# A change to a kernel

A Trainium2 kernel in Tile. Each change is traced through the code before it is run; then its result is given, and at the end why.

## The inputs

The reference program's inputs, by name, type and shape:

~~~text
x: float32 [16, 384, 16, 16]
L0_conv_qk_w: float32 [768, 384]
L0_conv_alpha: float32 [1, 12, 1, 1]
L0_conv_beta: float32 [1, 12, 1, 1]
L0_conv_gamma: float32 [1, 12, 1, 1]
L1_conv_dw_w: float32 [384, 1, 7, 7]
L1_conv_dw_b: float32 [384]
L1_conv_ln_g: float32 [384]
L1_conv_ln_b: float32 [384]
L1_conv_w1: float32 [384, 1536]
L1_conv_b1: float32 [1536]
L1_conv_grn_g: float32 [1536]
L1_conv_grn_b: float32 [1536]
L1_conv_w2: float32 [1536, 384]
L1_conv_b2: float32 [384]
L2_conv_fusion_w: float32 [384, 768]
L2_conv_fusion_b: float32 [384]
L2_conv_ln_w: float32 [384]
L2_conv_ln_b: float32 [384]
L3_conv_bn1_w: float32 [384]
L3_conv_bn1_b: float32 [384]
L3_conv_bn1_m: float32 [384]
L3_conv_bn1_v: float32 [384]
L3_conv_cw1: float32 [384, 384]
L3_conv_cb1: float32 [384]
L3_conv_dw: float32 [384, 1, 3, 3]
L3_conv_db: float32 [384]
L3_conv_bn2_w: float32 [384]
L3_conv_bn2_b: float32 [384]
L3_conv_bn2_m: float32 [384]
L3_conv_bn2_v: float32 [384]
L3_conv_cw2: float32 [384, 384]
L3_conv_cb2: float32 [384]
L3_conv_qkv_w: float32 [1152, 384]
L3_conv_proj_w: float32 [384, 384]
L3_conv_proj_b: float32 [384]
L3_conv_ln_w: float32 [384]
L3_conv_ln_b: float32 [384]
L3_conv_mlp_w1: float32 [384, 1536]
L3_conv_mlp_b1: float32 [1536]
L3_conv_mlp_w2: float32 [1536, 384]
L3_conv_mlp_b2: float32 [384]
~~~

## The kernel

This version passes the check below. Parts that the changes do not touch are left out, as marked.

~~~python
from contextlib import ExitStack
import concourse.bass as bass
import concourse.tile as tile
from concourse import mybir
from concourse.bass import ts
from concourse.masks import make_identity
from concourse._compat import with_exitstack
F32 = mybir.dt.float32
AF = mybir.ActivationFunctionType
ALU = mybir.AluOpType
AX = mybir.AxisListType
PSUM = bass.MemoryType.PSUM
P = 128
C = 384
NC = C // P
NB = 2
NF = 8
HW = 16
S = HW * HW
N = NF * S
HD = 32
NPAIR = C // (2 * HD)
FF = 4 * C
NFC = FF // P
BLK = 512
NBLK = N // BLK
NIP = NBLK
NQC = N // P
ADDS = ((4, 4, 4, 4), (4, 4, 4, 4))
XB, YB, SB = 12, 2, 22
TB = BLK // P
RB = 2 * HW
HD3 = 48
MOST = 1e18
NJ = 4
PJ = 2 * HD3
NZ = PJ + 2
_VECS = [
    ("alpha", 1), ("beta", 1), ("gamma", 1),
    ("L1_dw_w", 49), ("L1_dw_b", 1), ("L1_ln_g", 1), ("L1_ln_b", 1), ("L1_b2", 1),
    ("L2_fusion_b", 1), ("L2_ln_w", 1), ("L2_ln_b", 1),
    ("L3_bn1_w", 1), ("L3_bn1_b", 1), ("L3_bn1_m", 1), ("L3_bn1_v", 1), ("L3_cb1", 1),
# ... lines 43 to 46 left out
_WIDE = ["L1_b1", "L1_grn_g", "L1_grn_b", "L3_mlp_b1"]
_COL, _NCOL = {}, 0
# ... lines 49 to 54 left out
class InOrder:
    def __init__(self, tc, engine):
        self.tc, self.engine, self.last = tc, engine, None
    def __getattr__(self, name):
        make = getattr(self.engine, name)
        def pinned(*args, **kw):
            self.last = self.tc.keep_in_program_order(make(*args, **kw))
            return self.last
        return pinned
class Op:
    def __init__(self, engine, length, after=(), takes=(), gives=(), makes=None, lag=0.15, table=None):
        self.engine, self.length, self.after, self.lag = engine, length, after, lag
        self.takes, self.gives, self.makes, self.table = takes, gives, makes, table
        self.ready = None
class Plan:
    def __init__(self, room):
        self.room = {tag: [0.0] * n for tag, n in room.items()}
        self.free_at = {e: 0.0 for e in ("PE", "ACT", "DVE", "SP")}
        self.made, self.table = {}, None
    def start(self, op):
        at = self.free_at.get(op.engine, 0.0)
        for a in op.after:
            a = a if isinstance(a, Op) else self.made.get(a)
            if a is None or a.ready is None:
                return None
            at = max(at, a.ready)
        for tag, n in op.takes:
            free = self.room[tag]
            if len(free) < n:
                return None
            at = max(at, free[n - 1])
        if op.table and op.table != self.table:
            at += 1.3
        return at
    def run(self, op):
        at = self.start(op)
        assert at is not None
        for tag, n in op.takes:
            del self.room[tag][:n]
        if op.engine:
            self.free_at[op.engine] = at + op.length
        op.ready = at + op.length + op.lag
        for tag, n in op.gives:
            self.room[tag] = sorted(self.room[tag] + [op.ready] * n)
        if op.makes:
            self.made[op.makes] = op
        self.table = op.table or self.table
    def level(self):
        at = max(self.free_at.values())
        self.free_at = {e: at for e in self.free_at}
    def step(self, task):
        if task.head is None or self.start(task.head) is None:
            return False
        self.run(task.head)
        task.advance()
        return True
    def all(self, tasks, slack):
        while True:
            starts = []
            for t in tasks:
                at = None if t.head is None else self.start(t.head)
                if at is not None:
                    starts.append((at, t.rank, t))
            if not starts:
                assert all(t.head is None for t in tasks), [t.name for t in tasks if t.head]
                return
            first = min(starts, key=lambda s: s[:2])[0] + slack
            self.step(min((s for s in starts if s[0] <= first), key=lambda s: (s[1], s[0]))[2])
class Task:
    def __init__(self, name, rank, ops):
        self.name, self.rank, self.ops = name, rank, ops
        self.head = next(ops, None)
    def advance(self):
        self.head = next(self.ops, None)
def channel_means(dve, pool, X, cols, b):
    parts = pool.tile([P, NC, NBLK], F32, tag="parts", name=f"parts_{b}")
    gm = pool.tile([P, NC], F32, tag="gm", name=f"gm_{b}")
    def part(n):
        dve.tensor_reduce(parts[:, :, n], X[b][n], AX.X, ALU.add)
    def whole():
        dve.tensor_reduce(gm, parts, AX.X, ALU.add)
        dve.scalar_tensor_tensor(gm, gm, -1.0 / N, cols("gamma"), ALU.mult, ALU.mult)
    return gm, [*(lambda n=n: part(n) for n in range(NBLK)), whole]
def attention_general(tc, X, L0, block, col, cols, ident, first_loads):
    nc = tc.nc
    with ExitStack() as actx:
        wqp = actx.enter_context(tc.tile_pool(name="wqp", bufs=1))
        wqk_sb = wqp.tile([P, NC, 2, C], F32, name="wqk_sb")
        first_loads(wqk_sb)
        vp = actx.enter_context(tc.tile_pool(name="vp", bufs=NQC))
        qkp = actx.enter_context(tc.tile_pool(name="qkp", bufs=2))
        ep = actx.enter_context(tc.tile_pool(name="ep", bufs=2))
        np_ = actx.enter_context(tc.tile_pool(name="np", bufs=4))
        sp = actx.enter_context(tc.tile_pool(name="sp", bufs=2))
        ps1 = actx.enter_context(tc.tile_pool(name="ps1", bufs=2, space=PSUM))
        ps2 = actx.enter_context(tc.tile_pool(name="ps2", bufs=2, space=PSUM))
        psa = actx.enter_context(tc.tile_pool(name="psa", bufs=2, space=PSUM))
        def bank(name):
            return ps1.tile([P, BLK], F32, tag="bank", name=name)
        for b in range(NB):
            V = []
            for t in range(NQC):
                pt = bank(f"vt_{b}_{t}")
                for c in range(NC):
                    nc.tensor.transpose(
                        pt[:, ts(c, P)], X[b][t // TB][:, c, ts(t % TB, P)], ident
                    )
                v = vp.tile([P, NPAIR, 3, HD], F32, tag="v", name=f"v_{b}_{t}")
# ... lines 163 to 173 left out
            for pr in range(NPAIR):
                g, half = pr // 2, pr % 2
                q = qkp.tile([P, N], F32, tag="q", name=f"q_{b}_{pr}")
                k = qkp.tile([P, N], F32, tag="k", name=f"k_{b}_{pr}")
# ... lines 178 to 201 left out
                mx = sp.tile([P, 2 * NQC, NBLK], F32, tag="mx", name=f"mx_{b}_{pr}")
# ... lines 203 to 213 left out
                nm = sp.tile([P, 2 * NQC], F32, tag="nm", name=f"nm_{b}_{pr}")
# ... lines 215 to 217 left out
                nmT = sp.tile([2 * NQC, P], F32, tag="nmT", name=f"nmT_{b}_{pr}")
# ... lines 219 to 226 left out
                for n in range(NBLK):
                    av = psa.tile([P, BLK], F32, tag="av", name=f"av_{b}_{pr}_{n}")
                    for t in range(NQC):
                        st = ps2.tile([P, 2, BLK], F32, tag="st", name=f"st_{b}_{pr}_{n}_{t}")
# ... lines 231 to 239 left out
                        e = ep.tile([P, 2, BLK], F32, tag="e", name=f"e_{b}_{pr}_{n}_{t}")
                        nc.scalar.activation(e, st, AF.Exp)
                        for j in range(2):
                            nc.tensor.matmul(
# ... lines 244 to 246 left out
                                start=(t == 0),
                                stop=(t == NQC - 1),
                            )
                    if half == 0:
                        va[n] = np_.tile([P, BLK], F32, tag="va", name=f"va_{b}_{g}_{n}")
                        dn[n] = np_.tile([P, BLK], F32, tag="dn", name=f"dn_{b}_{g}_{n}")
                    for j in range(2):
                        at = slice(64 * half + HD * j, 64 * half + HD * (j + 1))
                        nc.scalar.copy(va[n][at, :], av[96 * j : 96 * j + HD, :])
                        nc.scalar.copy(dn[n][at, :], av[HD * (j + 1) : HD * (j + 2), :])
                    if half == 1:
                        xg = np_.tile([P, BLK], F32, tag="xg", name=f"xg_{b}_{g}_{n}", bufs=1)
                        nc.scalar.activation(
                            xg,
                            X[b][n][:, g, :],
                            AF.Identity,
                            scale=col("alpha", g),
                            bias=gm[:, g : g + 1],
                        )
                        nc.vector.reciprocal(dn[n], dn[n])
                        nc.vector.tensor_tensor(va[n], va[n], dn[n], ALU.mult)
                        nc.vector.scalar_tensor_tensor(
                            L0[b][n][:, g, :], va[n], col("beta", g), xg, ALU.mult, ALU.add
                        )
def attention(tc, X, L0, block, small, col, cols, ident, ones, load_qk, banks, fill, bound):
    nc = tc.nc
    pe, act, dve = (InOrder(tc, e) for e in (nc.tensor, nc.scalar, nc.vector))
    units = [(b, g) for b in range(NB) for g in range(NC)]
    with ExitStack() as actx:
        pool = lambda name, bufs, **kw: actx.enter_context(tc.tile_pool(name=name, bufs=bufs, **kw))
        wqk_sb = pool("wqp", 1).tile([P, NC, 2, C], F32, name="wqk_sb")
# ... lines 278 to 283 left out
        def bank2(name):
            return pst.tile([P, 2, BLK], F32, tag="st", name=name)
        banks.append(lambda name: bank2(name)[:, 0, :])
        fill(-1)
        def projections(b, g):
            made = {w: [None] * NBLK for w in "qkv"}
            u = b * NC + g
            def qk(j, n):
                w = "qk"[j]
                pp = bank2(f"p{w}_{u}_{n}")
                for c in range(NC):
                    pe.matmul(
                        pp[:, 0, :],
                        wqk_sb[:, c, j, ts(g, P)],
                        X[b][n][:, c, :],
                        start=(c == 0),
                        stop=(c == NC - 1),
                    )
                o = made[w][n] = small(f"{w}_{u}_{n}")
                (act.copy if j == 0 else dve.tensor_copy)(o, pp[:, 0, :])
            def values(n):
                pp = bank2(f"pv_{u}_{n}")
                for t in range(TB):
                    pe.transpose(pp[:, 0, ts(t, P)], X[b][n][:, g, ts(t, P)], ident)
                o = made["v"][n] = small(f"v_{u}_{n}")
                act.copy(o, pp[:, 0, :])
            step = lambda f, *a: lambda: f(*a)
            early = [step(qk, 1, 0), step(qk, 0, 0), step(values, 0)]
            for n in range(1, NBLK):
                early += [step(qk, 1, n), step(values, n)]
            late = [step(qk, 0, n) for n in range(1, NBLK)]
            return made, early, late
        due = {}
        def unit(u, made, gm):
            b, g = units[u]
            q, keys, v = made["q"], made["k"], made["v"]
            adds = ADDS[b]
            acc, sums, rs = {}, {}, {}
            def scores(n, t):
                es = []
                for i in range(2):
                    es.append(ep.tile([P, 2, BLK], F32, tag="e", name=f"e_{u}_{n}_{t}_{i}"))
                sts = [bank2(f"st_{u}_{n}_{t}_{i}") for i in range(2)]
                for h in range(4):
                    rows = slice(HD * h, HD * (h + 1))
                    pe.matmul(
                        sts[h // 2][:, h % 2, :],
                        keys[t // TB][rows, ts(t % TB, P)],
                        q[n][rows, :],
                        start=True,
                        stop=True,
                    )
                for i in range(2):
                    act.activation(es[i], sts[i], AF.Exp, scale=HD**-0.5)
                return es
            def weighted(n, t, es):
                if t == 0:
                    acc["av"] = pacc.tile([P, BLK], F32, tag="av", name=f"av_{u}_{n}")
                for h in range(4):
                    pe.matmul(
                        acc["av"][HD * h : HD * (h + 1), :],
                        v[t // TB][:, (t % TB) * P + HD * h : (t % TB) * P + HD * (h + 1)],
                        es[h // 2][:, h % 2, :],
                        start=(t == 0),
                        stop=(t == NQC - 1),
                    )
                at = t % adds[n]
                for i in range(2):
                    if at == 0:
                        sums[i] = es[i]
                    elif at == 1:
                        s = sp.tile([P, 2, BLK], F32, tag="s", name=f"s_{u}_{n}_{t}_{i}")
                        dve.tensor_tensor(s, sums[i], es[i], ALU.add)
                        sums[i] = s
                    else:
                        dve.tensor_tensor(sums[i], sums[i], es[i], ALU.add)
                k = (u * NBLK + n) * NQC + t
                if at == adds[n] - 1:
                    parts = 1 if t == NQC - 1 else adds[n]
                    for i in range(parts):
                        due.setdefault(k + 2 + i, []).append(
                            lambda i=i, summed=dict(sums): weights(
                                n, t, summed, ts(i, BLK // parts)
                            )
                        )
                for f in due.pop(k, ()):
                    f()
                if t == NQC - 1:
                    va = op.tile([P, BLK], F32, tag="va", name=f"va_{u}_{n}")
                    act.activation(va, acc["av"], AF.Copy, scale=1.0)
                    xg = op.tile([P, BLK], F32, tag="xg", name=f"xg_{u}_{n}")
                    act.activation(
                        xg, X[b][n][:, g, :], AF.Identity, scale=col("alpha", g), bias=gm
                    )
                    due[k + 2].append(lambda: finish(n, va, xg))
                    due.setdefault(k + 5, []).append(lambda: reciprocals(n))
            def weights(n, t, summed, at):
                if t == adds[n] - 1 and at.start == 0:
                    acc["dn"] = pacc.tile([P, BLK], F32, tag="dn", name=f"dn_{u}_{n}")
                for h in range(4):
                    pe.matmul(
                        acc["dn"][HD * h : HD * (h + 1), at],
                        ones[:, :HD],
                        summed[h // 2][:, h % 2, at],
                        start=(t == adds[n] - 1 and at.start == 0),
                        stop=(t == NQC - 1),
                    )
            def finish(n, va, xg):
                if g == 0:
                    L0[b][n] = block(f"l0_{b}_{n}")
                k = u * NBLK + n
                r = op.tile([P, BLK], F32, tag="r", name=f"r_{u}_{n}")
                act.activation(r, acc["dn"], AF.Identity, accum_out=bound[:, 0, k : k + 1])
                dve.reciprocal(r, r)
                rs[n] = r
                dve.tensor_tensor(va, va, r, ALU.mult)
                dve.scalar_tensor_tensor(
                    L0[b][n][:, g, :], va, col("beta", g), xg, ALU.mult, ALU.add
                )
            def reciprocals(n):
                k = u * NBLK + n
                junk = op.tile([P, BLK], F32, tag="junk", name=f"junk_{u}_{n}", bufs=1)
                act.activation(junk, rs.pop(n), AF.Identity, accum_out=bound[:, 1, k : k + 1])
            return scores, weighted
        means = [channel_means(dve, op, X, cols, b) for b in range(NB)]
        for b, (_, steps) in enumerate(means):
            for i, s in enumerate(steps):
                due[b * NC * NBLK * NQC - 36 * b + 3 * i] = [s]
        made, early, late_steps = projections(*units[0])
        for s in early:
            s()
        before = None
        for u, (b, g) in enumerate(units):
            steps = late_steps
            scores, weighted = unit(u, made, means[b][0][:, g : g + 1])
            if u + 1 < len(units):
                made, early, late_steps = projections(*units[u + 1])
                steps = steps + early
            for n in range(NBLK):
                for t in range(NQC):
                    es = scores(n, t)
                    if before:
                        before()
                    before = lambda f=weighted, a=(n, t, es): f(*a)
                    if t % 4 == 0 and steps:
                        steps.pop(0)()
                    fill((u * NBLK + n) * NQC + t)
            assert not steps
        before()
        for k in sorted(due):
            for f in due[k]:
                f()
        banks.pop()
@with_exitstack
def conv_seq_kernel(
    ctx: ExitStack,
    tc: tile.TileContext,
    x: bass.AP,
    wqk: bass.AP,
    vecs: bass.AP,
    w1: bass.AP,
    w2: bass.AP,
    fusion_wT: bass.AP,
# ... lines 447 to 455 left out
):
    nc = tc.nc
    fast = unsafe is not None
    const = ctx.enter_context(tc.tile_pool(name="const", bufs=1))
    blocks = ctx.enter_context(tc.tile_pool(name="blocks", bufs=XB))
    def block(name, tag="x"):
        return blocks.tile([P, NC, BLK], F32, tag=tag, name=name, bufs=XB if tag == "x" else YB)
    X = {b: [block(f"x_{b}_{n}") for n in range(NBLK)] for b in range(NB)}
    vec = const.tile([P, _NCOL], F32, name="vec")
    mk = const.tile([P, NZ + PJ], F32, name="mk")
    def load_x(b, n):
        nc.sync.dma_start(X[b][n], x[:, b, ts(n, BLK)].rearrange("(c p) n -> p c n", p=P))
    def load_qk(t, groups=range(NC)):
        for g in groups:
            for j in range(2):
                nc.sync.dma_start(
                    t[:, :, j, ts(g, P)], wqk[:, j, ts(g, P)].rearrange("(c p) o -> p c o", p=P)
                )
    def first_loads(t):
        load_qk(t, [0])
        for n in range(NBLK):
            load_x(0, n)
        load_qk(t, range(1, NC))
        nc.sync.dma_start(mk, masks)
        for n in range(NBLK):
            load_x(1, n)
    nc.scalar.dma_start(vec, vecs)
    ident = const.tile([P, P], F32, name="ident")
    make_identity(nc, ident)
    ones = const.tile([P, P], F32, name="ones")
    nc.vector.memset(ones, 1.0)
    def col(name, c, k=0):
        at, n = _COL[name]
        return vec[:, at + c * n + k : at + c * n + k + 1]
    def cols(name, n=NC):
        at, _ = _COL[name]
        return vec[:, at : at + n]
    def constant(value, name):
        t = const.tile([P, 1], F32, name=name)
        nc.vector.memset(t, value)
        return t
# ... lines 497 to 499 left out
    for k, bias in (("L3_bn1_", None), ("L3_bn2_", "L3_db")):
        sc = const.tile([P, NC], F32, name=f"sc_{k}")
        sh = const.tile([P, NC], F32, name=f"sh_{k}")
# ... lines 503 to 512 left out
    (sc1, sh1), (sc2, sh2) = bn
    dw3 = const.tile([P, NC, 9], F32, name="dw3")
# ... lines 515 to 520 left out
    fb = const.tile([P, NC], F32, name="fb")
    cb1 = const.tile([P, NC], F32, name="cb1")
    bound = const.tile([P, 2, NB * NC * NBLK], F32, name="bound")
# ... lines 524 to 526 left out
    def open_pool(name, bufs, **kw):
        pools[name] = ctx.enter_context(tc.tile_pool(name=name, bufs=bufs, **kw))
    def small(name):
        return pools["s"].tile([P, BLK], F32, tag="s", name=name)
    def mm(name):
        return banks[-1](name)
    def load(pool, name, src, shape, pn=P):
        t = pools[pool].tile([P, *shape], F32, tag=pool, name=name)
        nc.sync.dma_start(t[:pn], src.rearrange("(k p) o -> p k o", p=pn))
        return t
    def vector(n, **kw):
        return Op("DVE", 0.1 + 0.00104 * n, **kw)
    def scalar(n, **kw):
        return Op("ACT", 0.3 + 0.0007 * n, **kw)
    def tensor(n, **kw):
        return Op("PE", 0.00168 * n, **kw)
    plan = Plan({"s": SB, "mm": 8, "x": XB - 2 * NBLK, "y": YB, "wa": NC, "wb": NC})
    L0 = {b: [None] * NBLK for b in range(NB)}
    Y, W = {}, {}
    FG = FF // NC
    NG = FG // P
    def weights(pool, w, k, first):
        yield Op("SP", 2.5, takes=[(pool, 1)], makes=(pool, first, k), lag=0.0 if pool == "wa" and first + k == 0 else 3.0)
        W[pool, first, k] = (
            load(pool, f"{pool}_{first}_{k}", w[:, ts(k, FG)], (NC, FG))
            if pool == "wa"
            else load(pool, f"{pool}_{first}_{k}", w[ts(k, FG), :], (NG, C))
        )
# ... lines 555 to 568 left out
    def fusion_bias():
        yield tensor(NC, takes=[("mm", 1)])
        pm = mm("pm")
        pe.matmul(pm[:, :NC], ones, cols("L2_fusion_b"), start=True, stop=True)
        fm = pools["tiny"].tile([P, 1], F32, tag="fm1", name="fm1")
        yield vector(NC, gives=[("mm", 1)])
        dve.tensor_reduce(fm, pm[:, :NC], AX.X, ALU.add)
        yield vector(NC)
        dve.scalar_tensor_tensor(
            fb, fm.to_broadcast([P, NC]), -1.0 / C, cols("L2_fusion_b"), ALU.mult, ALU.add
        )
    def prepare():
        for k in range(2):
            fw = pools["tiny"].tile([P, NC], F32, tag="fm", name=f"fm_{k}")
            yield vector(NC * C, after=[("fw", k)])
            dve.tensor_reduce(fw, W["fw"][k], AX.X, ALU.add)
            yield vector(NC)
            dve.tensor_scalar(fw, fw, 1.0 / C, None, ALU.mult)
            yield vector(NC * C, makes=("fw ready", k))
            dve.tensor_tensor(
                W["fw"][k], W["fw"][k], fw.unsqueeze(2).to_broadcast([P, NC, C]), ALU.subtract
# ... lines 590 to 601 left out
        yield vector(NC, gives=[("mm", 1)])
        dve.tensor_tensor(cb1, pb[:, :NC], cols("L3_cb1"), ALU.add)
        yield vector(NC * C, makes="ca ready")
        dve.tensor_tensor(
            W["ca"], W["ca"], sc1.unsqueeze(2).to_broadcast([P, NC, C]), ALU.mult
        )
    def safety():
        yield vector(2 * NB * NC * NBLK)
        top = pools["tiny"].tile([P, 1], F32, tag="top", name="top")
        dve.tensor_reduce(top, bound, AX.XY, ALU.max)
        yield tensor(P, takes=[("mm", 1)])
        pt = mm("pt")
        pe.transpose(pt[:1, :P], top, ident)
        yield vector(P, gives=[("mm", 1)])
        flag = pools["tiny"].tile([1, 1], F32, tag="flag", name="flag")
# ... lines 617 to 620 left out
        dve.tensor_copy(unsafe, flag)
    def depthwise(y, src, weight, bias, taps, last, **kw):
        r = taps // 2
        s3, y3 = (t.rearrange("p (h w) -> p h w", w=RB) for t in (src, y))
        init = scalar(BLK, **kw)
        yield init
        act.activation(y, src, AF.Identity, scale=weight(r * taps + r), bias=bias)
        for dy in range(-r, r + 1):
            h0, h1 = max(0, -dy), HW - max(0, dy)
            for dx in range(-r, r + 1):
                if dy == 0 and dx == 0:
                    continue
                c0, c1 = max(0, -dx) * 2, (HW - max(0, dx)) * 2
                o = y3[:, h0:h1, c0:c1]
                end = dy == r and dx == r
                yield vector((h1 - h0) * (c1 - c0), after=[init], makes=last if end else None)
                dve.scalar_tensor_tensor(
                    o,
                    s3[:, h0 + dy : h1 + dy, c0 + 2 * dx : c1 + 2 * dx],
                    weight((dy + r) * taps + dx + r),
                    o,
                    ALU.mult,
                    ALU.add,
                )
    def convolutions():
        todo = [(0, 0, 0), (0, 1, 0), (0, 0, 1), (0, 0, 2), (0, 1, 1), (0, 1, 2)]
        todo += [(b, i, c) for b in range(NB) for i in range(NBLK) for c in range(NC)][YB * NC :]
        for b, i, c in todo:
            if c == 0:
                tag = "y" if b == 0 or i < YB else "x"
                after = [] if tag == "y" else [("x4", 0, NBLK - 1)]
                yield Op(None, 0.0, after=after, takes=[(tag, 1)], lag=0.0)
                Y[b, i] = block(f"y_{b}_{i}", tag)
            yield from depthwise(
                Y[b, i][:, c, :],
                L0[b][i][:, c, :],
                lambda k: col("L1_dw_w", c, k),
                col("L1_dw_b", c),
                7,
                ("y", b, i, c),
            )
    def paired(t):
        return t.rearrange("p (s f) -> p s f", f=2)
    def wide(t):
        return t.unsqueeze(1).to_broadcast([P, NC, BLK])
    def centred(d, src, name, after):
        a = vector(BLK, after=after, takes=[("s", 3)])
        yield a
        s = [small(f"s{k}_{name}") for k in range(NC)]
        dve.tensor_tensor(s[0], src[:, 0, :], src[:, 1, :], ALU.add)
        a = vector(BLK)
        yield a
        dve.tensor_tensor(s[0], s[0], src[:, 2, :], ALU.add)
        m = tensor(BLK, after=[a], takes=[("mm", 1)])
        yield m
# ... lines 676 to 678 left out
        yield a
        dve.scalar_tensor_tensor(d, wide(su), -1.0 / C, src, ALU.mult, ALU.add)
        return s, a
    def scaled(d, eps, name, after, s=None):
        sq = []
        for c in range(NC):
            sq.append(scalar(BLK, after=after, takes=[("s", 3)] if c == 0 and not s else []))
            yield sq[c]
            if not s:
                s = [small(f"s{k}_{name}") for k in range(NC)]
            act.activation(s[c], d[:, c, :], AF.Square)
        for c in range(1, NC):
            a = vector(BLK, after=sq[: c + 1])
            yield a
            dve.tensor_tensor(s[0], s[0], s[c], ALU.add)
        m = tensor(BLK, after=[a], takes=[("mm", 1)])
        yield m
# ... lines 696 to 698 left out
        yield a
        act.activation(s[1], sv, AF.Sqrt, scale=1.0 / C, bias=eps)
        a = Op("DVE", 3.3, after=[a])
        yield a
        dve.reciprocal(s[1], s[1])
        a = vector(NC * BLK, gives=[("s", 3)])
        yield a
        dve.tensor_tensor(d, d, wide(s[1]), ALU.mult)
        return a
    def affine(d, w, b, after):
        made = []
        for c in range(NC):
            made.append(scalar(BLK, after=[after]))
            yield made[c]
            act.activation(
                d[:, c, :], d[:, c, :], AF.Identity, scale=col(w, c), bias=col(b, c)
            )
        return made
    def hidden(d, first, bias, name, after, turn, done, last, extra=None):
        hid, made = [], []
# ... lines 719 to 745 left out
        return hid, made
    def second(hid, first, name, ready, last, before=None):
        po = []
        for f in range(NFC):
# ... lines 750 to 769 left out
    def layer1(b, i):
# ... lines 771 to 775 left out
        gx = pools["tiny"].tile([P, 2, NFC], F32, tag="gx", name=f"gx_{n}")
        squares = []
        def norms(f, h):
            for k in range(2):
                sq = Op("ACT", 0.6)
                yield sq
                junk = pools["tiny"].tile([P, S], F32, tag="junk", name=f"junk_{n}_{f}_{k}", bufs=1)
                act.activation(
                    junk, paired(h)[:, :, k], AF.Square, accum_out=gx[:, k, f : f + 1]
                )
            squares.append(sq)
        hid, _ = yield from hidden(
            y, 2 * b, "L1_b1", n, ds, order[b, i, 0], ("hid", b, i, 0), i == NBLK - 1, norms
        )
# ... lines 790 to 794 left out
        gs = pools["tiny"].tile([P, 2], F32, tag="gs", name=f"gs_{n}")
# ... lines 796 to 800 left out
        ready = Op("DVE", 1.0, after=[m], gives=[("mm", 1)])
        yield ready
        gm = pools["tiny"].tile([P, 2], F32, tag="gmean", name=f"gmean_{n}")
# ... lines 804 to 835 left out
    def centred_later(n, b, i):
        a = Op(None, 0.0, after=[("y", b, i, c) for c in range(NC)], lag=0.0)
        yield a
        return (yield from centred(Y[b, i], Y[b, i], n, [a]))
# ... lines 840 to 843 left out
        yield vector(n, after=after)
# ... lines 845 to 878 left out
    def layer2(b, i):
        n = f"l2_{b}_{i}"
        a = Op(None, 0.0, after=[("x1", b, i)], takes=[("x", 3)], lag=0.0)
        yield a
        xv = L0[b][i]
        t, ex, ey = (block(f"{k}_{n}") for k in ("t", "ex", "ey"))
        edges = yield from sobel(xv, t, ex, ey, [a])
        made = []
        for c in range(NC):
            for k, e in enumerate((ex, ey)):
                m = tensor(
                    NC * BLK,
                    after=[edges[k], ("fw ready", k)],
                    takes=[("mm", 1)] if k == 0 else [],
                )
# ... lines 894 to 896 left out
                for j in range(NC):
                    pe.matmul(
                        pf,
                        W["fw"][k][:, j, ts(c, P)],
                        e[:, j, :],
                        start=(k == 0 and j == 0),
                        stop=(k == 1 and j == NC - 1),
                    )
            made.append(scalar(BLK, after=[m], gives=[("mm", 1)]))
            yield made[c]
            act.activation(t[:, c, :], pf, AF.Identity, bias=fb[:, c : c + 1])
        a = yield from scaled(t, eps5, n, made)
        for c in range(NC):
            g = scalar(BLK, after=[a], table="gelu")
            yield g
            act.activation(
                t[:, c, :], t[:, c, :], AF.Gelu, scale=col("L2_ln_w", c), bias=col("L2_ln_b", c)
            )
        yield vector(NC * BLK, after=[g], gives=[("x", 3)], makes=("x2", b, i))
        dve.tensor_tensor(xv, xv, t, ALU.add)
    def layer3a(b, i):
        n = f"l3a_{b}_{i}"
        a = Op(None, 0.0, after=[("x2", b, i), "ca ready", "cb"], takes=[("x", 2)], lag=0.0)
        yield a
        h, g = block(f"h_{n}"), block(f"g_{n}")
        made = []
        for c in range(NC):
            m = tensor(NC * BLK, after=[a], takes=[("mm", 1)])
            yield m
            pc = mm(f"pc_{n}_{c}")
            for k in range(NC):
                pe.matmul(
                    pc,
                    W["ca"][:, k, ts(c, P)],
                    L0[b][i][:, k, :],
                    start=(k == 0),
                    stop=(k == NC - 1),
                )
            made.append(scalar(BLK, after=[m], gives=[("mm", 1)]))
            yield made[c]
            act.activation(h[:, c, :], pc, AF.Identity, bias=cb1[:, c : c + 1])
        for c in range(NC):
            yield from depthwise(
                g[:, c, :],
                h[:, c, :],
                lambda k: dw3[:, c, k : k + 1],
                sh2[:, c : c + 1],
                3,
                ("g", b, i, c),
                after=[made[c]],
            )
        for c in range(NC):
            m = tensor(
                NC * BLK, after=[("g", b, i, k) for k in range(NC)], takes=[("mm", 1)]
            )
            yield m
            pd = mm(f"pd_{n}_{c}")
            for k in range(NC):
                pe.matmul(
                    pd, W["cb"][:, k, ts(c, P)], g[:, k, :], start=(k == 0), stop=(k == NC - 1)
                )
            yield vector(
                BLK,
                after=[m],
                gives=[("mm", 1)] + ([("x", 2)] if c == NC - 1 else []),
                makes=("x3", b, i) if c == NC - 1 else None,
            )
            xv = L0[b][i][:, c, :]
            dve.scalar_tensor_tensor(xv, pd, col("L3_cb2", c), xv, ALU.add, ALU.add)
    def phi(o, t, s, pn, m):
        s = s[:pn, : t.shape[-1]]
        a = scalar(BLK, after=[m], gives=[("mm", 1)])
        yield a
        act.activation(s, t, AF.Square, bias=minus1[:pn])
        a = scalar(BLK, after=[a], table="exp")
        yield a
        act.activation(o, s, AF.Exp, scale=-0.5, bias=half1[:pn])
        return a
    def layer3b(b, i):
        n = f"l3b_{b}_{i}"
        xv = L0[b][i]
        a = Op(
            None, 0.0, after=[("x3", b, i), ("qkv", 2), "pw"], takes=[("s", 9)], lag=0.0
        )
        yield a
        kvs, sums = [], []
        for k in range(2):
            kps, vts, waits = [], [], []
# ... lines 985 to 1069 left out
        act.activation(z, pz, AF.Identity, bias=eps6)
# ... lines 1071 to 1099 left out
        for c in range(NC):
# ... lines 1101 to 1109 left out
            yield vector(
                BLK, after=[m], gives=[("mm", 1)], makes=("x4", b, i) if c == NC - 1 else None
            )
            xc = xv[:, c, :]
            dve.scalar_tensor_tensor(xc, pp, col("L3_proj_b", c), xc, ALU.add, ALU.add)
    def layer3c(b, i):
        n = f"l3c_{b}_{i}"
        a = Op(None, 0.0, after=[("x4", b, i)], takes=[("x", 1)], lag=0.0)
        yield a
        d = block(f"d_{n}")
        s, a = yield from centred(d, L0[b][i], n, [a])
        a = yield from scaled(d, eps5, n, [a], s)
        ds = yield from affine(d, "L3_ln_w", "L3_ln_b", a)
        last = i == NBLK - 1
        hid, made = yield from hidden(
            d, 2 * b + 1, "L3_mlp_b1", n, ds, order[b, i, 1], ("hid", b, i, 1), last
        )
        po, m = yield from second(hid, 2 * b + 1, n, made, last)
        for c in range(NC):
            a = vector(
# ... lines 1130 to 1136 left out
            dve.scalar_tensor_tensor(
                o, po[c], col("L3_mlp_b2", c), L0[b][i][:, c, :], ALU.add, ALU.add
            )
            yield Op("SP", 0.1, after=[a], gives=[("s", 1)], lag=2.5)
            nc.sync.dma_start(out[b, i, ts(c, P), :], o)
    turns = [(b, i, k) for b in range(NB) for k in range(2) for i in range(NBLK)]
    order = {t: (("hid", *turns[k - 1]) if k else None) for k, t in enumerate(turns)}
    bias = Task("bias", 0, fusion_bias())
    conv = Task("conv", 90, convolutions())
    def chain(*parts):
        for p in parts:
            yield from p
    tasks = []
    for b in range(NB):
        for i in range(NBLK):
            tasks.append(Task(f"mid_{b}_{i}", 10, chain(layer2(b, i), layer3a(b, i), layer3b(b, i))))
            tasks.append(Task(f"l3c_{b}_{i}", 30, layer3c(b, i)))
            tasks.append(Task(f"l1_{b}_{i}", 20, layer1(b, i)))
    lead = next(t for t in tasks if t.name == "l1_0_0")
    if fast:
        open_pool("s", SB)
        open_pool("tiny", 2)
        def fill(t):
            if t < 0:
                while plan.step(bias):
                    pass
            if ("y", 0, YB - 1, NC - 1) not in plan.made:
                if t >= 2 * TB * TB and t % 8:
                    assert plan.step(conv)
            elif t % 2:
                plan.step(lead)
        attention(
            tc, X, L0, block, small, col, cols, ident, ones, first_loads, banks, fill, bound
        )
    else:
        attention_general(tc, X, L0, block, col, cols, ident, first_loads)
        open_pool("s", SB)
        open_pool("tiny", 2)
    open_pool("wa", NC, reuse_waits="tile")
    open_pool("wb", NC, reuse_waits="tile")
    open_pool("wm", 7, reuse_waits="tile")
    open_pool("wp", 1, reuse_waits="tile")
    open_pool("mm", 8, space=PSUM, reuse_waits="tile")
    banks[:] = [lambda name: pools["mm"].tile([P, BLK], F32, tag="mm", name=name)]
    if not fast:
        while plan.step(bias):
            pass
    plan.level()
    sets = [(w1, w2), (mlp_w1, mlp_w2)] * NB
    def mlp_weights(pool, which):
        return Task(
            f"{pool}_{which[0]}",
            0,
            chain(
                *(
                    weights(pool, sets[s][pool == "wb"], k, s)
                    for s in which
                    for k in range(NC)
                )
            ),
        )
    loads = [mlp_weights("wa", [0]), mlp_weights("wb", [0]), Task("wm", 0, middle_weights())]
    loads += [mlp_weights(pool, range(1, 2 * NB)) for pool in ("wa", "wb")]
    tasks = loads + [Task("prepare", 1, prepare())] + tasks + [conv]
    if fast:
        tasks.append(Task("safety", 99, safety()))
    plan.all(tasks, 0.2)
_OUT = ((NB, NIP, C, BLK), "float32")
def _layout(i):
    import numpy as np
    def rows(v):
        return np.ascontiguousarray(v)
    a = {}
    x = np.asarray(i["x"]).reshape(NB, NIP, 2, C, HW, HW)
    a["x"] = rows(x.transpose(3, 0, 1, 4, 5, 2)).reshape(C, NB, N)
    a["wqk"] = rows(np.asarray(i["L0_conv_qk_w"]).T).reshape(C, 2, C)
    def perch(name):
        v = np.asarray(i[name])
        if name in ("L0_conv_alpha", "L0_conv_beta", "L0_conv_gamma"):
            v = np.repeat(v.reshape(-1), HD)
        v = v.reshape(-1, P, v.size // (NFC * P if v.size == FF else C))
        return v.transpose(1, 0, 2).reshape(P, -1)
    full = {n: "L0_conv_" + n for n in ("alpha", "beta", "gamma")}
    names = [n for n, _ in _VECS] + _WIDE
    a["vecs"] = rows(
        np.concatenate(
            [perch(full.get(n) or n.replace("_", "_conv_", 1)) for n in names], axis=1
        )
    )
# ... lines 1226 to 1240 left out
def kernel(**inputs):
    import numpy as np
    import concourse.bacc as bacc
    from concourse.bass_utils import run_bass_kernel_spmd
    nc = bacc.Bacc("TRN2", target_bir_lowering=False, num_devices=1)
    arrays, args = {}, []
    for name, a in _layout(inputs).items():
        arrays[f"in_{name}_dram"] = a
        args.append(
            nc.dram_tensor(
# ... lines 1251 to 1254 left out
    args.append(
        nc.dram_tensor(
# ... lines 1257 to 1259 left out
    with tile.TileContext(nc) as tc:
        with tc.tile_pool(name="choice", bufs=1) as pool:
            unsafe = pool.tile([1, 1], mybir.dt.int32, name="unsafe")
# ... lines 1263 to 1271 left out
~~~

## The check

Each version is built for the chip and then run in the instruction-level simulator with its race detector on. The run must end, and the outputs must be finite and agree with the reference within bounds. A version can fail by a data race, a semaphore race, a deadlock, NaN or inf, wrong values, a read of memory that it has not written, or a refusal by the build. The simulator fills memory that was never written with NaN and refuses most reads of bytes that still belong to an earlier tile. Tile gives a tile its slot at its first write; tiles of one tag take their slots in the order in which the code first writes them, while other ready work may be reordered; a deadlock over slots is found when the kernel is built.

## Change 1, to the kernel above

~~~diff
--- before.py
+++ after.py
@@ -26,6 +26,7 @@
 NBLK = N // BLK
 NIP = NBLK
 NQC = N // P
+FIRST = NBLK * NQC // 2 + 12
 ADDS = ((4, 4, 4, 4), (4, 4, 4, 4))
 XB, YB, SB = 12, 2, 22
 TB = BLK // P
@@ -102,6 +103,9 @@
     def level(self):
         at = max(self.free_at.values())
         self.free_at = {e: at for e in self.free_at}
+    def mark(self, key):
+        self.made[key] = Op(None, 0.0, lag=0.0)
+        self.made[key].ready = 0.0
     def step(self, task):
         if task.head is None or self.start(task.head) is None:
             return False
@@ -301,16 +305,18 @@
                     )
                 o = made[w][n] = small(f"{w}_{u}_{n}")
                 (act.copy if j == 0 else dve.tensor_copy)(o, pp[:, 0, :])
+                return 2.7 - 0.6 * j
             def values(n):
                 pp = bank2(f"pv_{u}_{n}")
                 for t in range(TB):
                     pe.transpose(pp[:, 0, ts(t, P)], X[b][n][:, g, ts(t, P)], ident)
                 o = made["v"][n] = small(f"v_{u}_{n}")
                 act.copy(o, pp[:, 0, :])
+                return 0.5
             step = lambda f, *a: lambda: f(*a)
             early = [step(qk, 1, 0), step(qk, 0, 0), step(values, 0)]
-            for n in range(1, NBLK):
-                early += [step(qk, 1, n), step(values, n)]
+            early += [step(qk, 1, 1), step(qk, 1, 2), step(values, 1)]
+            early += [step(qk, 1, 3), step(values, 2), step(values, 3)]
             late = [step(qk, 0, n) for n in range(1, NBLK)]
             return made, early, late
         due = {}
@@ -318,7 +324,7 @@
             b, g = units[u]
             q, keys, v = made["q"], made["k"], made["v"]
             adds = ADDS[b]
-            acc, sums, rs = {}, {}, {}
+            acc, sums = {}, {}
             def scores(n, t):
                 es = []
                 for i in range(2):
@@ -376,7 +382,6 @@
                         xg, X[b][n][:, g, :], AF.Identity, scale=col("alpha", g), bias=gm
                     )
                     due[k + 2].append(lambda: finish(n, va, xg))
-                    due.setdefault(k + 5, []).append(lambda: reciprocals(n))
             def weights(n, t, summed, at):
                 if t == adds[n] - 1 and at.start == 0:
                     acc["dn"] = pacc.tile([P, BLK], F32, tag="dn", name=f"dn_{u}_{n}")
@@ -394,16 +399,19 @@
                 k = u * NBLK + n
                 r = op.tile([P, BLK], F32, tag="r", name=f"r_{u}_{n}")
                 act.activation(r, acc["dn"], AF.Identity, accum_out=bound[:, 0, k : k + 1])
-                dve.reciprocal(r, r)
-                rs[n] = r
-                dve.tensor_tensor(va, va, r, ALU.mult)
-                dve.scalar_tensor_tensor(
-                    L0[b][n][:, g, :], va, col("beta", g), xg, ALU.mult, ALU.add
-                )
-            def reciprocals(n):
-                k = u * NBLK + n
-                junk = op.tile([P, BLK], F32, tag="junk", name=f"junk_{u}_{n}", bufs=1)
-                act.activation(junk, rs.pop(n), AF.Identity, accum_out=bound[:, 1, k : k + 1])
+                def invert(i):
+                    dve.reciprocal(r[:, ts(i, P)], r[:, ts(i, P)])
+                def scale():
+                    junk = op.tile([P, BLK], F32, tag="junk", name=f"junk_{u}_{n}", bufs=1)
+                    act.activation(junk, r, AF.Identity, accum_out=bound[:, 1, k : k + 1])
+                    dve.tensor_tensor(va, va, r, ALU.mult)
+                def put():
+                    dve.scalar_tensor_tensor(
+                        L0[b][n][:, g, :], va, col("beta", g), xg, ALU.mult, ALU.add
+                    )
+                todo = [*(lambda i=i: invert(i) for i in range(TB)), scale, put]
+                for i, f in enumerate(todo):
+                    due.setdefault((k + 1) * NQC + 2 + i, []).append(f)
             return scores, weighted
         means = [channel_means(dve, op, X, cols, b) for b in range(NB)]
         for b, (_, steps) in enumerate(means):
@@ -422,16 +430,17 @@
             for n in range(NBLK):
                 for t in range(NQC):
                     es = scores(n, t)
+                    added = 0.0
                     if before:
                         before()
                     before = lambda f=weighted, a=(n, t, es): f(*a)
-                    if t % 4 == 0 and steps:
-                        steps.pop(0)()
-                    fill((u * NBLK + n) * NQC + t)
+                    if t in (0, 4, 8) and steps:
+                        added = steps.pop(0)()
+                    fill((u * NBLK + n) * NQC + t, added)
             assert not steps
         before()
-        for k in sorted(due):
-            for f in due[k]:
+        while due:
+            for f in due.pop(min(due)):
                 f()
         banks.pop()
 @with_exitstack
@@ -642,22 +651,37 @@
                     ALU.mult,
                     ALU.add,
                 )
+    def together(*parts):
+        parts = [[next(p), p] for p in parts]
+        while parts:
+            for p in list(parts):
+                yield p[0]
+                p[0] = next(p[1], None)
+                if p[0] is None:
+                    parts.remove(p)
     def convolutions():
-        todo = [(0, 0, 0), (0, 1, 0), (0, 0, 1), (0, 0, 2), (0, 1, 1), (0, 1, 2)]
-        todo += [(b, i, c) for b in range(NB) for i in range(NBLK) for c in range(NC)][YB * NC :]
-        for b, i, c in todo:
-            if c == 0:
-                tag = "y" if b == 0 or i < YB else "x"
-                after = [] if tag == "y" else [("x4", 0, NBLK - 1)]
-                yield Op(None, 0.0, after=after, takes=[(tag, 1)], lag=0.0)
-                Y[b, i] = block(f"y_{b}_{i}", tag)
-            yield from depthwise(
-                Y[b, i][:, c, :],
-                L0[b][i][:, c, :],
-                lambda k: col("L1_dw_w", c, k),
-                col("L1_dw_b", c),
-                7,
-                ("y", b, i, c),
+        todo = [[(0, 0, 0), (0, 1, 0)], [(0, 0, 1), (0, 0, 2)], [(0, 1, 1), (0, 1, 2)]]
+        todo += [[(b, i, c) for c in range(NC)] for b in range(NB) for i in range(NBLK)][YB:]
+        for chunks in todo:
+            for b, i, c in chunks:
+                if c == 0:
+                    tag = "y" if b == 0 or i < YB else "x"
+                    after = [] if tag == "y" else [("x4", 0, NBLK - 1)]
+                    yield Op(None, 0.0, after=after, takes=[(tag, 1)], lag=0.0)
+                    Y[b, i] = block(f"y_{b}_{i}", tag)
+            yield from together(
+                *(
+                    depthwise(
+                        Y[b, i][:, c, :],
+                        L0[b][i][:, c, :],
+                        lambda k, c=c: col("L1_dw_w", c, k),
+                        col("L1_dw_b", c),
+                        7,
+                        ("y", b, i, c),
+                        after=[("l0", b, i, c)],
+                    )
+                    for b, i, c in chunks
+                )
             )
     def paired(t):
         return t.rearrange("p (s f) -> p s f", f=2)
@@ -935,16 +959,20 @@
             made.append(scalar(BLK, after=[m], gives=[("mm", 1)]))
             yield made[c]
             act.activation(h[:, c, :], pc, AF.Identity, bias=cb1[:, c : c + 1])
-        for c in range(NC):
-            yield from depthwise(
-                g[:, c, :],
-                h[:, c, :],
-                lambda k: dw3[:, c, k : k + 1],
-                sh2[:, c : c + 1],
-                3,
-                ("g", b, i, c),
-                after=[made[c]],
-            )
+        yield from together(
+            *(
+                depthwise(
+                    g[:, c, :],
+                    h[:, c, :],
+                    lambda k, c=c: dw3[:, c, k : k + 1],
+                    sh2[:, c : c + 1],
+                    3,
+                    ("g", b, i, c),
+                    after=[made[c]],
+                )
+                for c in range(NC)
+            )
+        )
         for c in range(NC):
             m = tensor(
                 NC * BLK, after=[("g", b, i, k) for k in range(NC)], takes=[("mm", 1)]
@@ -1156,15 +1184,23 @@
     if fast:
         open_pool("s", SB)
         open_pool("tiny", 2)
-        def fill(t):
+        room = 0.0
+        def fill(t, added=0.0):
+            nonlocal room
             if t < 0:
                 while plan.step(bias):
                     pass
-            if ("y", 0, YB - 1, NC - 1) not in plan.made:
-                if t >= 2 * TB * TB and t % 8:
-                    assert plan.step(conv)
-            elif t % 2:
+                return
+            if t % NQC == 9 and t > NQC:
+                u, i = divmod(t // NQC - 1, NBLK)
+                plan.mark(("l0", u // NC, i, u % NC))
+            room = min(3.0, room + 2.2 + added - 2.28 * (t % 4 != 1) - 0.8 * (2 < t % NQC < 9))
+            if ("y", 0, 0, NC - 1) in plan.made and t % 4 == 0:
                 plan.step(lead)
+            while t >= FIRST and room > 0 and ("y", 0, YB - 1, NC - 1) not in plan.made:
+                if not plan.step(conv):
+                    break
+                room -= 0.56
         attention(
             tc, X, L0, block, small, col, cols, ident, ones, first_loads, banks, fill, bound
         )
@@ -1182,6 +1218,10 @@
         while plan.step(bias):
             pass
     plan.level()
+    for b in range(NB):
+        for i in range(NBLK):
+            for c in range(NC):
+                plan.mark(("l0", b, i, c))
     sets = [(w1, w2), (mlp_w1, mlp_w2)] * NB
     def mlp_weights(pool, which):
         return Task(
~~~

### Trace

1. The hunks, in order.
- `FIRST = NBLK * NQC // 2 + 12` is 4*16//2+12 = 44.
- `Plan.mark` puts a ready Op into `made`.
- `qk` and `values` return numbers, and the `early` list is reordered (tag "s").
- `rs` and the `reciprocals` entry go.
- `finish` is split into four `invert`, one `scale` and one `put`, queued in `due` (tags r, va, xg, junk, and `bound`).
- Projections pop at t in (0, 4, 8), and `fill` gets `added`. The tail drain becomes `while due`.
- `together` interleaves depthwise generators in `convolutions` and `layer3a`.
- `fill` gets a budget `room`, gates on "l0" keys, and starts `lead` earlier.
- "l0" keys are all marked after `plan.level()`.

2. Names. Is each new name bound before use? `FIRST` follows NBLK and NQC. `room` is assigned in the kernel function before the nested `fill` declares `nonlocal room`. `fill(-1)` uses the default `added`, runs bias to its end and returns. `step` is `lambda: f(*a)`, so `steps.pop(0)()` yields 2.7, 2.1 or 0.5, never None.

3. Does `assert not steps` hold? A unit has 3 late steps and 9 early ones of the next: 12. Pops are 3 per n over 4 n: 12. The last unit has 3. Order in a unit: q1, q2, q3 at n=0, t=0, 4, 8; then k0, q0, v0 in n=1; k1, k2, v1 in n=2; k3, v2, v3 in n=3. q1 is needed at n=1, and every early tile exists before the next unit's first `scores`. All 12 names are still produced once.

4. The `due` queue. For (u,n), k in `weighted` at t=15 is 16K+15 with K = u*4+n. `due[k + 2]` exists, because at==3 has just done `setdefault(k + 2 + i)` with one part. `finish` therefore runs at 16(K+1)+1, after the last denominator matmul in the same list. It queues 16(K+1)+2 through +7, all later keys. K=0: finish at 17, inverts 18..21, scale 22, put 23. K=11: finish at 193, across the change of batch; the closure keeps unit 2's `acc`, `g`, `b`.
 Could the next "dn" replace `acc["dn"]` first? Its first matmul is at t=3+2, key 16(K+1)+5, after finish at +1. No.

5. The tail. The last `weighted` is key 383. Remaining keys are 384 (the fourth part for t=11) and 385 (weights for t=15, finish). A loop over `sorted(due)` would miss keys added later, but `while due: for f in due.pop(min(due))` takes 384, 385, then 386 to 391. So the last `bound[:, 1, 23]` is written before `safety` reads it, and the last `L0` is written too.

6. The split arithmetic. r is written by ACT over 512 columns with the accumulator into `bound[:, 0, k]`. Four reciprocals cover columns 0:128 to 384:512 in place. `scale` then reads all of r on ACT into junk and `bound[:, 1, k]`, and multiplies va. Tile orders these reads and writes. Buffer counts of `op` are left out, but va and xg live from key 16K+15 to 16(K+1)+7 and r from +1 to +6; the next ones come 16 keys later, so even one buffer each holds.

7. Marks against writes. `weighted` of key j runs in iteration j+1, so put for K is emitted in iteration 16(K+1)+8. The mark happens at `t % NQC == 9`, t = 16(K+1)+9, with `divmod(t // NQC - 1, NBLK)` = (u, n). t=25 gives (0,0), so key ("l0",0,0,0); t=153 gives K=8, u=2, i=0: ("l0",0,0,2). t=9 is excluded by `t > NQC`. Convolution reads are therefore emitted after the put, and Tile orders the rest. K=23 is marked after attention, before `plan.all`.

8. `together`. Generator arguments are unpacked eagerly, so `L0[b][i]` must be a tile by then. The first conv step is at t>=44; `L0[0][1]` is set by finish key 33, in iteration 34. Weight lambdas bind `c=c`. `p[0] = next(p[1], None)` emits the op right after its plan entry, and the last op of a part is emitted before removal. `init` is passed by `after=[...]` through `**kw`; later ops wait for `init`. The slice `[YB:]` drops (0,0) and (0,1), which the three first pairs cover: 6 chunks, none twice.

9. The `while` loop in `fill`. It ends when room<=0, when `plan.step(conv)` is False, or when ("y",0,1,2) is made. `run` makes the key before `advance` emits, but both lie in one `step`, so `lead` never sees an unwritten y. A blocked gate now breaks instead of failing an assert.

10. Slots of tag "s" with `lead` inside attention. At n=3, t=8 the live tiles are q3, four k, four v and nine of the next unit: 18. `centred` takes 3, reused by `scaled`: 21 of SB = 22. At the next unit's t=0 `before()` finishes the old v before q1 is made. No allocation waits on a later release.

11. Can `lead` hold a PSUM tile across the end of attention? It steps once per 4 t, so a matmul's bank is read 4 t later. During those steps one "st" slot stays held; the rest serve scores, whose exps depend only on earlier work. Pool counts are left out; even with one slot left the PE order gives sts[0], exp, sts[1], with no cycle.
 For the end: budget per 16 t is 35.2 - 27.36 - 4.8 + 5.3 = 8.34, or 0.52 per t at 0.56 a step. Pair one takes 100 steps from t=44, to about t=152; pair two has its second gate at 153 and 98 steps, to about t=258. `lead` then has about 30 turns (260 to 380) for roughly 17 steps: one gate, four in `centred`, nine in `scaled`, three in `affine`. A straddle would need its first turn near 340 or 368. `hidden` then appears to need "wa" weights that load only after attention; its lines are left out, as are parts of `layer1`, `centred` and `scaled`.

12. Later planning. Marks exist for every (b, i, c), so `conv` cannot stay blocked on "l0". In `layer3a` each part waits on `made[c]`, and the pd matmuls still wait for all three "g" keys. The y and x counts taken are unchanged. For b=1 two y blocks may hold 2 of 4 x slots; `layer1` returns them without needing x in the printed lines, though part of it is left out.

13. Weighing. No fault was met. The riskiest new access is the convolution's read of `L0` inside attention, now that `put` comes later; `after=[("l0", b, i, c)]` with the mark at t%16 == 9, one iteration after put, closes it. The remaining doubt lies in `lead`'s unseen steps and the planner's greedy order. The forecast is a pass.

Verdict before the run: it passes the check (chance of passing: 86 in 100).

### Result

The version passed the check. It also gave the right result on a Trainium2 chip.

## Why change 1 passed

A near version read memory that it had not written, or went out of bounds:

~~~text
RuntimeError: Attempt to read data for sbuf tensor l0_0_0_606 (id: 100) accessed memory that's uninitialized
~~~

From that version to this one:

~~~diff
--- before.py
+++ after.py
@@ -104,4 +104,7 @@
         at = max(self.free_at.values())
         self.free_at = {e: at for e in self.free_at}
+    def mark(self, key):
+        self.made[key] = Op(None, 0.0, lag=0.0)
+        self.made[key].ready = 0.0
     def step(self, task):
         if task.head is None or self.start(task.head) is None:
@@ -676,4 +679,5 @@
                         7,
                         ("y", b, i, c),
+                        after=[("l0", b, i, c)],
                     )
                     for b, i, c in chunks
@@ -1188,9 +1192,13 @@
                     pass
                 return
+            if t % NQC == 9 and t > NQC:
+                u, i = divmod(t // NQC - 1, NBLK)
+                plan.mark(("l0", u // NC, i, u % NC))
             room = min(3.0, room + 2.2 + added - 2.28 * (t % 4 != 1) - 0.8 * (2 < t % NQC < 9))
             if ("y", 0, 0, NC - 1) in plan.made and t % 4 == 0:
                 plan.step(lead)
             while t >= FIRST and room > 0 and ("y", 0, YB - 1, NC - 1) not in plan.made:
-                assert plan.step(conv)
+                if not plan.step(conv):
+                    break
                 room -= 0.56
         attention(
@@ -1211,4 +1219,8 @@
             pass
     plan.level()
+    for b in range(NB):
+        for i in range(NBLK):
+            for c in range(NC):
+                plan.mark(("l0", b, i, c))
     sets = [(w1, w2), (mlp_w1, mlp_w2)] * NB
     def mlp_weights(pool, which):
~~~

The easiest place to break is the convolution's read of `L0` while attention still runs. Channel 2 of `l0_0_0` is written by `put` for K=8: key 151, called in iteration 152. By the printed budget, room is 2.76 at t=44 and the running sum is 57.46 at t=144. At 0.56 a step that allows 103 steps. The first pair takes 100, so the first read of channel 2, step 102, would be emitted at t=144, eight iterations before its write.

The near version has no `after=[("l0", b, i, c)]` and no mark, and `assert plan.step(conv)` never finds conv blocked. Its message names `l0_0_0` as uninitialized. The channel is likely 2, since channel 1 is put in iteration 88.

Here the mark for `("l0", 0, 0, 2)` comes at t=153, so the init waits and `if not plan.step(conv): break` lets the loop go on. Once the read is emitted after the write, Tile orders the two.

The deciding rule comes from the code and message: in straight code like this, Tile by itself orders a read only behind a write already emitted.

The trace in hindsight. Step 7 decided it: put in iteration 16(K+1)+8, mark one later. Step 13 named the right access and closing line.

Step 11 is false in "to about t=152": with room already 2.76 at t=44, pair one ends by t=144. The gate therefore really holds conv back for some nine iterations, which "second gate at 153" made look like a near coincidence. Pair two then ends near 256, so the turns of `lead` from 260 to 380 stand (31).

The trace said that its account of `lead` past the printed steps rested on left-out lines of `layer1`, `hidden`, `centred` and `scaled`, and that the counts of `op` and the PSUM pools are unseen. The pass settles those doubts for this build; the chip run also gave the right result.

To carry over. When a change delays a tile's last write and lets a time budget decide when its reader is emitted, run the budget to the first read of each slice and compare it with the iteration that emits the write. Check that a key marked after that write gates the reader.
